# A change to a kernel

A Trainium2 kernel in raw Bass. Each change is traced through the code before it is run; then its result is given, and at the end why.

## The inputs

The reference program's inputs, by name, type and shape:

~~~text
x: float32 [4, 512, 128]
ctx_1024: float32 [4, 77, 128]
itok_BxS_0_1023: int32 [4, 512]
itok_BxS2_0_2047: int32 [4, 77]
mask_Bx1xSxS2_if1: int32 [4, 1, 512, 77]
L0_xattn_W_out: float32 [128, 128]
L0_xattn_b_out: float32 [128]
L0_ffn_W1: float32 [8, 128, 512]
L0_ffn_b1: float32 [8, 512]
L0_ffn_W2: float32 [8, 512, 128]
L0_ffn_b2: float32 [8, 128]
L0_ffn_Wr: float32 [128, 8]
L0_ffn_br: float32 [8]
L1_xattn_W_q: float32 [128, 128]
L1_xattn_b_q: float32 [128]
L1_xattn_W_k: float32 [128, 128]
L1_xattn_b_k: float32 [128]
L1_xattn_W_v: float32 [128, 128]
L1_xattn_b_v: float32 [128]
L1_ffn_router_w: float32 [128, 8]
L1_ffn_router_b: float32 [8]
L1_ffn_sw1: float32 [128, 256]
L1_ffn_sb1: float32 [256]
L1_ffn_sw2: float32 [256, 128]
L1_ffn_sb2: float32 [128]
L1_ffn_rw1: float32 [8, 128, 256]
L1_ffn_rb1: float32 [8, 256]
L1_ffn_rw2: float32 [8, 256, 128]
L1_ffn_rb2: float32 [8, 128]
L2_xattn_q1_w: float32 [128, 128]
L2_xattn_q2_w: float32 [128, 128]
L2_xattn_kv1_w: float32 [256, 128]
L2_xattn_kv2_w: float32 [256, 128]
L2_xattn_proj_w: float32 [128, 128]
L2_xattn_proj_b: float32 [128]
L2_xattn_norm_w: float32 [128]
L2_xattn_lambda_1: float32 [1, 16, 1, 1]
L2_xattn_lambda_2: float32 [1, 16, 1, 1]
L2_ffn_Wg: float32 [128, 8]
L2_ffn_bg: float32 [8]
L2_ffn_W1: float32 [8, 128, 512]
L2_ffn_b1: float32 [8, 512]
L2_ffn_W2: float32 [8, 512, 128]
L2_ffn_b2: float32 [8, 128]
L3_xattn_Wqkv: float32 [384, 128]
L3_xattn_Wout: float32 [128, 128]
L3_xattn_b_out: float32 [128]
L3_xattn_Wgate: float32 [128, 128]
L3_xattn_b_gate: float32 [128]
L3_xattn_gamma: float32 [128]
L3_xattn_beta: float32 [128]
L3_ffn_rms_weight: float32 [128]
L3_ffn_gate_w: float32 [8, 128]
L3_ffn_w1: float32 [8, 448, 128]
L3_ffn_w2: float32 [8, 128, 448]
L3_ffn_w3: float32 [8, 448, 128]
~~~

## The kernel

This version passes the check below. Parts that the changes do not touch are left out, as marked.

~~~python
from contextlib import ExitStack
import numpy as np
import concourse.bass as bass
from concourse import mybir
F32 = mybir.dt.float32
F32R = mybir.dt.float32r
I32 = mybir.dt.int32
U32 = mybir.dt.uint32
ALU = mybir.AluOpType
ACT = mybir.ActivationFunctionType
AX = mybir.AxisListType
P = 128
B, S, K, D = 4, 512, 77, 128
# ... lines 14 to 18 left out
E = 8
# ... lines 20 to 35 left out
NVB = -(-NBLK // VB)
# ... lines 37 to 39 left out
EARLY = NT - TG
TILES = 2 * B * S // SLOTS + E - 1
FULL = {f: 2 * EARLY * P // SLOTS - E + 1 for f in ("L2f", "L3f")}
# ... lines 43 to 67 left out
FFNS = {
    "L0f": dict(experts=8, chunks=4, rows=128, gated=False, act=ACT.Gelu),
    "L1f": dict(experts=9, chunks=2, rows=128, gated=False, act=ACT.Gelu),
    "L2f": dict(experts=8, chunks=4, rows=128, gated=False, act=ACT.Gelu_apprx_tanh),
    "L3f": dict(experts=8, chunks=4, rows=112, gated=True, act=ACT.Silu),
# ... lines 73 to 75 left out
def build(nc, x_in, par_in, mask_in, w_in, out, sorted_rows_of, sorted_y, q_dram, keys_dram, gates_dram):
# ... lines 77 to 90 left out
    class Signal:
        def __init__(self, role, total):
            sm, base = roles.get(role) or (ctx.enter_context(nc.semaphore(role)), 0)
            self.sem, self.base, self.total = sm, base, total
            roles[role] = (sm, base + total)
        def at(self, n):
            return self.base + n
    def sem(name, total=1):
        return Signal(name, total)
    with ctx:
# ... lines 101 to 186 left out
        counts = sb("counts", [P, 5, E + 1])
# ... lines 188 to 190 left out
        picks = sb("picks", [P, 4, EARLY, E])
        picked = sb("picked", [P, 2, EARLY])
# ... lines 193 to 199 left out
        PS = ctx.enter_context(nc.psum_tensor("PS", [P, 8, 512], F32))
# ... lines 201 to 211 left out
        v_step = plain_sem("vector_step")
# ... lines 213 to 218 left out
            def one(self):
                self.n += 1
                return 1
# ... lines 222 to 227 left out
        def views(f):
# ... lines 229 to 233 left out
            w3 = reg[:, a:2 * a].rearrange("p (e h) -> p e h", e=n) if c["gated"] else None
            o = 2 * a if c["gated"] else a
# ... lines 236 to 271 left out
        def kv_stage(tag):
# ... lines 273 to 275 left out
            total = first_vb + (NVB if multi else 0) + (tag == "L3x")
            in_psum = total - (tag == "L0x")
            kv_psum = sem("kv_psum", in_psum)
            kv_read = sem("kv_read", total)
# ... lines 280 to 394 left out
            def vector_blocks(v, st, which):
                for i in which:
                    n, j0, j1 = first_vb + i, VB * i, min(VB * i + VB, NBLK)
                    v.wait_ge(kv_psum.sem, kv_psum.at(in_psum - total + n + 1))
# ... lines 399 to 444 left out
            return dict(parts=parts, pool=pool_ctx if tag == "L3x" else None, tensor_start=tensor_start,
                        vector_values=vector_values, vector_blocks=vector_blocks, vector_low=vector_low, keysT=keysT, kT_ready=keys_ready or (kT_ready, 1),
                        all_read=(kv_read, total))
# ... lines 448 to 691 left out
        def wide_stage(tag, q_ready, kv, nm, lead, frees, route):
# ... lines 693 to 736 left out
            def extras(n):
# ... lines 738 to 757 left out
                for kind, at in (("rows", 3), ("logits", 0), ("ranks", 1 if n == steps - 1 else 2)):
                    if route["due"](kind, n) is not None:
                        parts[at].append((kind, route["due"](kind, n)))
# ... lines 761 to 1045 left out
            def scalar(a, st):
# ... lines 1047 to 1068 left out
                for n in range(steps + 3):
# ... lines 1070 to 1077 left out
                    if route["due"]("rows", n) is not None:
                        route["scalar_rows"](a, route["due"]("rows", n), bank_of(("rows", route["due"]("rows", n))))
# ... lines 1080 to 1571 left out
                        nc.tensor.matmul(PS[:, 7, i * P:i * P + P], pc("before"), oh, start=True, stop=True)
# ... lines 1573 to 1738 left out
        def sparse_route(tag, x_ready):
# ... lines 1740 to 1742 left out
            full = FULL[tag]
            late_banks = {"L2f": (6, 7, 6, 7), "L3f": (0, 1, 2, 3)}[tag]
            last_part = len(parts) - 1
            step_of = {
                "L2f": dict(statistics=(8, 14, 20, 26), apply=(9, 15, 21), rows=(9, 15, 21), logits=(10, 16, 22), read=(10, 16, 22),
                            choose=(10, 16, 22), second=(11, 17, 22), ranks=(12, 18, 23), place=(13, 19, 23)),
                "L3f": dict(statistics=(6, 10, 14, 18), apply=(7, 11, 15), logits=(8, 12, 16), read=(9, 13, 17),
                            choose=(13, 17), second=(13, 17), ranks=(13, 17), place=(14, 18)),
            }[tag]
            def due(step, u):
                return step_of[step].index(u) if u in step_of[step] else None
# ... lines 1754 to 1769 left out
            totals_psum = sem("totals", 1)
# ... lines 1771 to 1773 left out
            gates_ready = sem("gates", 1)
            full_ready = sem("full_tile_places", 1 if full else 0)
            full_scattered = sem("full_rows_scattered", 16 * 2 * EARLY if full else 0)
            scattered = sem("rows_scattered", 16 * 2 * (NT - EARLY if full else NT))
            ranks_bank = {}
            def logits_group(u):
                return due("logits", u)
            def ranks_part(u):
                return due("ranks", u)
# ... lines 1783 to 1795 left out
            def tensor_ranks(pe, part, bank):
# ... lines 1797 to 1800 left out
                place = PS[:, bank, 0:2 * n]
                nc.tensor.matmul(place, pc("before"), onehots[:, :, t0:t1, :], start=True, stop=False)
                nc.tensor.matmul(place, pc("ones"), earlier_sum[:, :, t0:t1, :], start=False, stop=False)
                nc.tensor.matmul(place[:, 0:n], pc("ones"), earlier_sum[:, 1, t0:t1, :], start=False, stop=False)
                last = nc.tensor.matmul(place[:, n:2 * n], pc("ones"), earlier_sum[:, 0, t0 + 1:t1 + 1, :], start=False, stop=True)
                if tag == "L2f":
                    within = PS[:, bank, 2 * n:4 * n]
                    nc.tensor.matmul(within, pc("before"), onehots[:, :, t0:t1, :], start=True, stop=False)
                    last = nc.tensor.matmul(within, pc("ones"), earlier_sum[:, :, t0:t1, :], start=False, stop=True)
                if t1 == EARLY:
                    last = nc.tensor.matmul(PS[:, bank, 256:256 + 2 * E], pc("ones"), earlier_sum[:, :, EARLY, :], start=True, stop=True)
# ... lines 1812 to 1877 left out
            def choose_second(v, st, part):
# ... lines 1879 to 1884 left out
                if part == 0:
                    nc.vector.memset(earlier_sum[:, :, 0, :], 0.0).then_inc(v_step, st.one())
                    if t1 == 2 * TG:
                        oh = onehots[:, :, 0:t1, :].rearrange("p a (h j) e -> p a h j e", h=2)
                        total = earlier_sum[:, :, 1:t1 + 1, :].rearrange("p a (h j) e -> p a h j e", h=2)
                        nc.vector.tensor_copy(total[:, :, :, 0, :], oh[:, :, :, 0, :]).then_inc(v_step, st.one())
                        v.wait_ge(v_step, st.n)
                        for j in range(1, TG):
                            nc.vector.tensor_tensor(total[:, :, :, j, :], total[:, :, :, j - 1, :], oh[:, :, :, j, :], ALU.add)\
                                .then_inc(v_step, st.one())
                            v.wait_ge(v_step, st.n)
                        nc.vector.tensor_tensor(total[:, :, 1, :, :], total[:, :, 1, :, :],
                                                total[:, :, 0, TG - 1, :].unsqueeze(2).to_broadcast([P, 2, TG, E]), ALU.add)\
# ... lines 1898 to 1907 left out
            def place(v, st, part, bank):
# ... lines 1909 to 1929 left out
            def vector_middle(v, st, u):
                if due("statistics", u) is not None:
                    statistics(v, st, due("statistics", u))
# ... lines 1933 to 1935 left out
            def vector_step_first(v, st, n, bank_of):
                if due("place", n) in (0, 1):
                    place(v, st, due("place", n), bank_of(("ranks", due("place", n))))
            def vector_inside(v, st, n):
                if due("apply", n) is not None:
                    apply(v, st, due("apply", n))
            def vector_step(v, st, n, bank_of):
                if n == 0:
                    ids = rows[:, :, :, D].bitcast(U32)
                    nc.vector.tensor_copy(ids, pc("row_ids").rearrange("p (a t) -> p a t", a=2)).then_inc(ids_ready.sem, 1)
                if due("read", n) is not None:
                    read_logits(v, st, due("read", n), bank_of(("logits", due("read", n))))
                if due("choose", n) is not None:
                    choose(v, st, due("choose", n))
                if due("second", n) is not None:
                    choose_second(v, st, due("second", n))
                if due("place", n) == 2:
                    place(v, st, 2, bank_of(("ranks", 2)))
                    full_table(v, st)
                if due("statistics", n) is not None:
                    statistics(v, st, due("statistics", n))
            def vector_between(v, st, u):
                if due("apply", u) is not None:
                    apply(v, st, due("apply", u))
            def vector_start(v, st, u, bank_of):
                if due("read", u) is not None:
                    read_logits(v, st, due("read", u), bank_of(("logits", due("read", u))))
                if due("choose", u) is not None:
                    choose(v, st, due("choose", u))
                if due("second", u) is not None:
# ... lines 1966 to 1971 stand in the diff
                n = 2 if tag == "L3f" else 1
                p.wait_ge(var_ready.sem, var_ready.at(g + 1))
                nc.gpsimd.tensor_tensor(rstd[:, 0:n, c], vare[:, 0:n, c],
                                        mhalf[:, 0:n * width].rearrange("p (n t) -> p n t", n=n), ALU.pow).then_inc(rstd_ready.sem, 1)
            def pool_scatter(p, part, which):
                t0, t1 = parts[part]
                n = t1 - t0
                p.wait_ge(emptied[tag], 16 * (E + 1))
                p.wait_ge(ids_ready.sem, ids_ready.at(1))
                p.wait_ge(second_ready.sem, second_ready.at(groups_before(t1)))
                p.wait_ge(places_ready.sem, places_ready.at(part + 1))
                for k in which:
                    i, t = k // n, t0 + k % n
                    nc.gpsimd.indirect_dma_start(sorted_x, bass.IndirectOffsetOnAxis(ap=row_at[:, i * NT + t:i * NT + t + 1], axis=0),
                                                 rows[:, i, t, :], None).then_inc((full_scattered if full and t < EARLY else scattered).sem, 16)
            def pool_tile(p, st, t):
                g, left = divmod(t - 8, TG)
                if left == 0 and 0 <= g < 2:
                    pool_power(p, g)
            def pool_tail(p):
                pool_scatter(p, 0, range(0, 4))
                pool_power(p, 2)
                pool_scatter(p, 0, range(4, 16))
            def late_tensor(pe):
                tensor_rows(pe, late, late_banks[0])
                tensor_logits(pe, late, late_banks[1])
                late_ranks(pe)
            def late_ranks(pe):
                tensor_ranks(pe, last_part, late_banks[2])
                nc.tensor.matmul(PS[:, late_banks[3], 0:2 * E], pc("ones"), earlier_sum[:, :, NT, :], start=True, stop=True)\
                    .then_inc(totals_psum.sem, 1)
            def late_scalar(a, st):
                scalar_rows(a, late, late_banks[0])
                scalar_gates(a)
            def scalar_gates(a):
                a.wait_ge(gap_ready.sem, gap_ready.at(1))
                nc.scalar.activation(gate[:, 2, :], gate[:, 2, :], ACT.Exp).then_inc(exp_ready.sem, 1)
            def late_choose(v, st):
                read_logits(v, st, late, late_banks[1])
                choose(v, st, last_part)
                choose_second(v, st, last_part)
                nc.vector.tensor_tensor(gate[:, 2, :], top[:, 1, :], top[:, 0, :], ALU.subtract).then_inc(gap_ready.sem, 1)
# ... lines 2014 to 2025 stand in the diff
                                        pc("earlier").rearrange("p (e k) -> p e k", e=E + 1), ALU.mult).then_inc(v_step, st.one())
                v.wait_ge(v_step, st.n)
                nc.vector.tensor_reduce(start, sums, AX.X, ALU.add).then_inc(v_step, st.one())
                v.wait_ge(v_step, st.n)
            def tile_list(v, st, start, gap, first, n, ready, out):
                passed = compared[:, 0:n * E].rearrange("p (i e) -> p i e", e=E)
                expert, place_of = tile_sums[:, 0, 0:n], tile_sums[:, 1, 0:n]
                nc.vector.tensor_tensor(passed, start[:, 1:E + 1].unsqueeze(1).to_broadcast([P, n, E]),
                                        pc("tile_number")[:, 0:n].unsqueeze(2).to_broadcast([P, n, E]), ALU.is_le).then_inc(v_step, st.one())
                v.wait_ge(v_step, st.n)
                nc.vector.tensor_reduce(expert, passed[:, :, 0:E - 1], AX.X, ALU.add).then_inc(v_step, st.one())
                v.wait_ge(v_step, st.n)
                nc.vector.tensor_tensor(passed, passed, gap.unsqueeze(1).to_broadcast([P, n, E]), ALU.mult).then_inc(v_step, st.one())
                v.wait_ge(v_step, st.n)
                nc.vector.tensor_reduce(place_of, passed, AX.X, ALU.add).then_inc(v_step, st.one())
                v.wait_ge(v_step, st.n)
                if first is None:
                    nc.vector.scalar_tensor_tensor(place_of, pc("tile_number")[:, 0:n], float(SLOTS), place_of, ALU.mult, ALU.add).then_inc(v_step, st.one())
                else:
                    nc.vector.tensor_tensor(place_of, first, place_of, ALU.add).then_inc(v_step, st.one())
                v.wait_ge(v_step, st.n)
                nc.vector.tensor_copy(out, tile_sums[:, :, 0:n]).then_inc(ready.sem, 1)
            def full_table(v, st):
                part = [t1 for _, t1 in parts].index(EARLY)
                v.wait_ge(ranks_psum.sem, ranks_psum.at(part + 1))
                total = PS[:, ranks_bank[part], 256:256 + 2 * E].rearrange("p (a e) -> p a e", a=2)
                n_rows, n_full, gap, start = counts[:, 0, 0:E], counts[:, 1, 0:E], counts[:, 2, 0:E], counts[:, 3, :]
                nc.vector.tensor_copy(counts[:, 4, 0:E], total[:, 0, :]).then_inc(v_step, st.one())
                v.wait_ge(v_step, st.n)
                nc.vector.scalar_tensor_tensor(n_rows, total[:, 1, :], -float(SLOTS), counts[:, 4, 0:E], ALU.add, ALU.add).then_inc(v_step, st.one())
                v.wait_ge(v_step, st.n)
                pairs = compared[:, 0:E * E].rearrange("p (e k) -> p e k", e=E)
                nc.vector.tensor_tensor(pairs, n_rows.unsqueeze(2).to_broadcast([P, E, E]),
                                        pc("thresholds").rearrange("p (e k) -> p e k", e=E), ALU.is_ge).then_inc(v_step, st.one())
                v.wait_ge(v_step, st.n)
                nc.vector.tensor_reduce(n_full, pairs, AX.X, ALU.add).then_inc(v_step, st.one())
                v.wait_ge(v_step, st.n)
                nc.vector.tensor_scalar(gap, n_full, -float(SLOTS), float(REGION), ALU.mult, ALU.add).then_inc(v_step, st.one())
                sums_over_experts(v, st, n_full, start)
                tile_list(v, st, start, gap, None, full, full_ready, full_at[:, :, :])
                nc.vector.tensor_scalar(start, start, float(full), None, ALU.min).then_inc(v_step, st.one())
                nc.vector.memset(taken[:, E:E + 1], 0.0).then_inc(v_step, st.one())
                v.wait_ge(v_step, st.n)
                nc.vector.tensor_tensor(taken[:, 0:E], start[:, 1:E + 1], start[:, 0:E], ALU.subtract).then_inc(v_step, st.one())
                v.wait_ge(v_step, st.n)
                nc.vector.tensor_scalar(region_gap[:, :], taken[:, 1:E + 1], float(SLOTS), float(REGION), ALU.mult, ALU.add).then_inc(v_step, st.one())
                nc.vector.tensor_scalar(tile_from[:, :], pc("tile_number"), taken[:, 0:1], float(SLOTS), ALU.add, ALU.mult).then_inc(v_step, st.one())
                v.wait_ge(v_step, st.n)
            def tile_table(v, st):
                v.wait_ge(totals_psum.sem, totals_psum.at(1))
                total = PS[:, late_banks[3], 0:2 * E].rearrange("p (a e) -> p a e", a=2)
                n_rows, n_tiles, gap, start = counts[:, 0, 0:E], counts[:, 1, 0:E], counts[:, 2, 0:E], counts[:, 3, :]
                nc.vector.tensor_copy(counts[:, 4, 0:E], total[:, 0, :]).then_inc(v_step, st.one())
                v.wait_ge(v_step, st.n)
                nc.vector.tensor_tensor(n_rows, counts[:, 4, 0:E], total[:, 1, :], ALU.add).then_inc(v_step, st.one())
                v.wait_ge(v_step, st.n)
                pairs = compared[:, 0:E * E].rearrange("p (e k) -> p e k", e=E)
                nc.vector.tensor_tensor(pairs, n_rows.unsqueeze(2).to_broadcast([P, E, E]),
                                        pc("thresholds").rearrange("p (e k) -> p e k", e=E), ALU.is_gt).then_inc(v_step, st.one())
                v.wait_ge(v_step, st.n)
                nc.vector.tensor_reduce(n_tiles, pairs, AX.X, ALU.add).then_inc(v_step, st.one())
                v.wait_ge(v_step, st.n)
                if full:
                    nc.vector.scalar_tensor_tensor(gap, n_tiles, -float(SLOTS), region_gap[:, :], ALU.mult, ALU.add).then_inc(v_step, st.one())
                    nc.vector.tensor_tensor(n_rows, n_tiles, taken[:, 0:E], ALU.subtract).then_inc(v_step, st.one())
                    v.wait_ge(v_step, st.n)
                    sums_over_experts(v, st, n_rows, start)
                    tile_list(v, st, start, gap, tile_from[:, 0:TILES - full], TILES - full, tiles_ready, tile_at[:, :, 0:TILES - full])
                else:
                    nc.vector.tensor_scalar(gap, n_tiles, -float(SLOTS), float(REGION), ALU.mult, ALU.add).then_inc(v_step, st.one())
                    sums_over_experts(v, st, n_tiles, start)
                    tile_list(v, st, start, gap, None, TILES, tiles_ready, tile_at[:, :, :])
            def gates(v, st):
                v.wait_ge(exp_ready.sem, exp_ready.at(1))
                ratio, w1, w2, work = gate[:, 2, :], gate[:, 0, :], gate[:, 1, :], gate[:, 3, :]
                nc.vector.tensor_scalar(work, ratio, 1.0, None, ALU.add).then_inc(v_step, st.one())
                v.wait_ge(v_step, st.n)
                if tag == "L3f":
                    nc.vector.reciprocal(w1, work).then_inc(v_step, st.one())
                    v.wait_ge(v_step, st.n)
                    nc.vector.tensor_tensor(w2, ratio, w1, ALU.mult).then_inc(gates_ready.sem, 1)
                    return
                nc.vector.reciprocal(work, work).then_inc(v_step, st.one())
                all_second = compared[:, 0:NT * E].rearrange("p (t e) -> p t e", e=E)
                nc.vector.tensor_tensor(all_second, onehots[:, 1, :, :],
                                        counts[:, 4, 0:E].unsqueeze(1).to_broadcast([P, NT, E]), ALU.mult).then_inc(v_step, st.one())
                v.wait_ge(v_step, st.n)
                nc.vector.tensor_reduce(w1, all_second, AX.X, ALU.add).then_inc(v_step, st.one())
                v.wait_ge(v_step, st.n)
                nc.vector.tensor_tensor(rank_in[:, 1, :], rank_in[:, 1, :], w1, ALU.add).then_inc(v_step, st.one())
                v.wait_ge(v_step, st.n)
                nc.vector.tensor_scalar(rank_in[:, :, :], rank_in[:, :, :], float(CAPACITY), None, ALU.is_lt).then_inc(v_step, st.one())
                nc.vector.tensor_tensor(w2, ratio, work, ALU.mult).then_inc(v_step, st.one())
                v.wait_ge(v_step, st.n)
                nc.vector.tensor_tensor(w1, work, rank_in[:, 0, :], ALU.mult).then_inc(v_step, st.one())
                v.wait_ge(v_step, st.n)
                nc.vector.tensor_tensor(w2, w2, rank_in[:, 1, :], ALU.mult).then_inc(gates_ready.sem, 1)
            def late_pool(p, st):
                pool_scatter(p, 1, range(2))
                pool_power(p, late)
                pool_scatter(p, 1, range(2, 2 * TG))
            def late_scatter(p):
                pool_scatter(p, last_part, range(2 * (parts[-1][1] - parts[-1][0])))
            return dict(logits_group=logits_group, ranks_part=ranks_part, rows_read=rows_read, logits_read=logits_read,
                        ranks_read=ranks_read, tensor_rows=tensor_rows, tensor_logits=tensor_logits, tensor_ranks=tensor_ranks,
                        scalar_rows=scalar_rows, vector_start=vector_start, vector_between=vector_between, vector_middle=vector_middle, vector_step=vector_step, vector_step_first=vector_step_first, vector_inside=vector_inside, due=due, pool_power=pool_power, pool_scatter=pool_scatter,
                        pool_tile=pool_tile, pool_tail=pool_tail, late=dict(tensor=late_tensor, scalar=late_scalar, vector=late_vector, pool=late_pool),
                        late_apply=lambda v, st: apply(v, st, late), late_rows=lambda pe: tensor_rows(pe, late, late_banks[0]),
                        late_logits=lambda pe: tensor_logits(pe, late, late_banks[1]), late_ranks=late_ranks,
                        late_turned=lambda a: rows_turned(a, late, late_banks[0]), late_copied=lambda a: rows_copied(a, late), scalar_gates=scalar_gates,
                        late_choose=late_choose, late_place=late_place, tile_table=tile_table, gates=gates,
                        late_power=lambda p: pool_power(p, late), late_scatter=late_scatter,
                        full_ready=full_ready, full_scattered=full_scattered,
                        tiles_ready=tiles_ready, gates_ready=gates_ready, scattered=scattered)
        def sparse_stage(tag, ro, kv=None, after_nm=None, keys=None, before=None):
            kv_parts = kv["parts"] if kv else {}
            def kv_part(engine, step, *args):
                f = kv_parts.get(engine, {}).get(step)
                if f:
                    f(*args)
            full = FULL[tag]
            late_inside = tag == "L2f"
            edge = full if late_inside else 0
            c = FFNS[tag]
            chunks, rows, act, gated = c["chunks"], c["rows"], c["act"], c["gated"]
            hid = chunks * rows
            mats = 2 if gated else 1
            halves = (halves_3 if gated else halves_2)[:, :].rearrange("p (b m u h) -> p b m u h", b=2, m=mats, u=2)
            sorted_x = sorted_rows_of[tag]
            x_slots, y_slots, pack_slots, y_back = tile_rows[tag], tile_out[tag], packs[tag], returned[tag]
            y_bank, x_bank = (6, 7) if gated else (4, 3)
            h_banks = (0, 1, 2) if gated else (0, 1, 2, 5)
            n_banks = len(h_banks)
            per_pack = [len(range(i, TILES, 4)) for i in range(4)]
            per_rows = [len(range(i, TILES, 8)) for i in range(8)]
            pack_loaded = [sem(f"pack_loaded{i}", 16 * per_pack[i]) for i in range(4)]
            x_slot_loaded = [sem(f"x_slot_loaded{i}", 16 * per_rows[i]) for i in range(8)]
            y_scattered = [sem(f"y_scattered{i}", 32 * per_pack[i]) for i in range(4)]
            y_back_loaded = [sem(f"group_loaded{g}", 32) for g in range(NG)]
            second_scaled = sem("second_scaled", NG)
            xT_psum = sem("tile_xT_psum", TILES)
            xT_up = sem("upper_half", TILES)
            xT_low = sem("lower_half", TILES)
            w_up_ready = sem("weights_upper", TILES)
            w_low = [sem(f"tile_w_lower{m}", TILES) for m in range(mats)]
            h_psum = sem("tile_h_psum", TILES * chunks)
            s_ready = sem("tile_silu", TILES * chunks if gated else 0)
            h_ready = sem("tile_h_gated" if gated else "tile_h", TILES * chunks)
            y_psum = sem("tile_y_psum", TILES)
            y_ready = sem("tile_y_biased" if not gated else "tile_y", TILES)
            residual = sem("moe_residual", NT if gated else 0)
# ... lines 2177 to 2181 left out
                return pack_slots[0:rows, i % 4, mats * hid:mats * hid + chunks * D].rearrange("p (c d) -> p c d", c=chunks)
            def biases(i):
                at = mats * hid + chunks * D
                return pack_slots[:, i % 4, at:at + chunks], pack_slots[:, i % 4, at + chunks:at + chunks + D]
            def y_rows(i, g):
                return sorted_y[i * NT * P:(i + 1) * NT * P, :].rearrange("(p t) d -> p t d", t=NT)[:, TG * g:TG * g + TG, :]
            def sync(sp):
                SPE = mybir.EngineType.SP
                def load_pack(i):
                    if i >= 4:
                        sp.wait_ge(y_ready.sem, y_ready.at(i - 3))
                    sp.dma_start(pack_slots[:, i % 4, :], w_in[tag][0][:, bass.ds(experts[i], 1), :].rearrange("p o c -> p (o c)"))\
                        .then_inc(pack_loaded[i % 4].sem, 16)
                def load_rows(i):
                    if i >= 8:
                        sp.wait_ge(y_scattered[i % 4].sem, y_scattered[i % 4].at(32 * (i // 4 - 1)))
                    sp.dma_start(x_slots[:, i % 8, :, :], sorted_x[bass.ds(starts[i], SLOTS), :].rearrange("(j p) c -> p j c", p=P))\
                        .then_inc(x_slot_loaded[i % 8].sem, 16)
                experts, starts = {}, {}
                def load_places(i0, i1):
                    at, ready, n0 = (full_at, ro["full_ready"], 0) if i0 < full else (tile_at, ro["tiles_ready"], full)
                    for kind, where, most in ((0, experts, E - 1), (1, starts, SORTED - SLOTS)):
                        got = values(at[0:1, kind, i0 - n0:i1 - n0], SPE, most, sp, ready)
                        where.update(zip(range(i0, i1), got))
                if full:
                    done, n_done = before["products"]
                    sp.wait_ge(done.sem, done.at(n_done))
                    load_places(0, 2)
# ... lines 2210 to 2221 stand in the diff
                        for i in range(full, full + 2):
                            load_pack(i)
                    sp.wait_ge(ro["scattered"].sem, ro["scattered"].at(16 * 2 * (NT - EARLY)))
                    for i in range(full, full + 2):
                        load_rows(i)
                    if not late_inside:
                        for i in range(full, full + 2):
                            load_pack(i)
                    load_places(full + 2, full + 4)
                    first = full + 2
                else:
                    load_places(0, 2)
                    for i in range(2):
                        load_pack(i)
                    load_places(2, 4)
                    sp.wait_ge(ro["scattered"].sem, ro["scattered"].at(16 * 2 * NT))
                    for i in range(2):
                        load_rows(i)
                    for i in range(2, 4):
                        load_pack(i)
                        load_rows(i)
                    load_places(4, 6)
                    first = 4
                for i in range(first, first + 2):
                    load_rows(i)
                for i in range(first, TILES):
                    if (i - first) % 2 == 0 and i + 2 < TILES:
                        load_places(i + 2, min(i + 4, TILES))
                    load_pack(i)
# ... lines 2251 to 2256 left out
            def tensor(pe):
# ... lines 2258 to 2291 left out
                if late_inside:
                    ro["late_rows"](pe)
                turn(0)
                if late_inside:
                    ro["late_logits"](pe)
                turn(1)
                hidden(0)
                if late_inside:
                    ro["late_ranks"](pe)
# ... lines 2301 to 2311 left out
            def scalar(a, st):
                def upper(i):
# ... lines 2314 to 2316 left out
                    scale = pc("L3f_rms") if gated else 1.0
# ... lines 2318 to 2326 left out
                def activate(i):
                    for k in range(chunks):
                        n = i * chunks + k
                        a.wait_ge(h_psum.sem, h_psum.at(n + 1))
                        if gated:
# ... lines 2332 to 2341 left out
                if late_inside:
                    ro["late_turned"](a)
                upper(0)
                if late_inside:
                    ro["late_copied"](a)
                upper(1)
                activate(0)
                for i in range(TILES):
# ... lines 2350 to 2356 left out
                    if i == edge - 1:
                        if late_inside:
                            ro["scalar_gates"](a)
# ... lines 2360 to 2364 left out
                    if gated:
# ... lines 2366 to 2374 left out
                a.wait_ge(ro["gates_ready"].sem, ro["gates_ready"].at(1))
# ... lines 2376 to 2380 left out
            def vector(v, st):
                def lower(i):
                    v.wait_ge(xT_up.sem, xT_up.at(i + 1))
                    up, low = xT_slots[:, i % 2, 0, :].bitcast(F32), xT_slots[:, i % 2, 1, :]
                    if gated:
# ... lines 2386 to 2394 left out
                def multiply(i):
                    for k in range(chunks):
                        n = i * chunks + k
                        v.wait_ge(s_ready.sem, s_ready.at(n + 1))
                        if k == 0 and i >= 2:
                            v.wait_ge(y_psum.sem, y_psum.at(i - 1))
                        nc.vector.tensor_tensor(hT[0:rows, i % 2, k, 0:SLOTS], gact[0:rows, n % 3, :],
                                                PS[0:rows, 3 + n % 3, 0:SLOTS], ALU.mult).then_inc(h_ready.sem, 1)
                def residual_scales():
                    nc.vector.tensor_scalar(scales[:, 0, :], rstd[:, 0, :], 1.0, None, ALU.add).then_inc(v_step, st.one())
                    nc.vector.tensor_tensor(scales[:, 1, :], mv[:, :, 0], rstd[:, 0, :], ALU.mult).then_inc(v_step, st.one())
                    v.wait_ge(v_step, st.n)
                def scale_residual(t):
                    nc.vector.tensor_scalar(X[:, t, :], X[:, t, :], scales[:, 0, t:t + 1], scales[:, 1, t:t + 1], ALU.mult, ALU.subtract)\
                        .then_inc(residual.sem, 1)
                lower_weights(0)
                lower_weights(1)
                if late_inside:
                    ro["late_apply"](v, st)
                lower(0)
                if late_inside:
                    ro["late_choose"](v, st)
                lower(1)
                if late_inside:
                    ro["late_place"](v, st)
                if gated:
                    multiply(0)
                for i in range(TILES):
                    if i + 2 < TILES:
# ... lines 2424 to 2433 stand in the diff
                        scale_residual(i - 3)
                    if not gated:
                        v.wait_ge(y_psum.sem, y_psum.at(i + 1))
                        if i >= 4:
                            v.wait_ge(y_scattered[i % 4].sem, y_scattered[i % 4].at(32 * (i // 4)))
                        nc.vector.tensor_tensor(y_slots[:, i % 4, :, :], PS[:, y_bank, 0:2 * D].rearrange("p (j d) -> p j d", j=2),
                                                biases(i)[1].unsqueeze(1).to_broadcast([P, 2, D]), ALU.add).then_inc(y_ready.sem, 1)
                    if i == edge - 1:
                        lower_weights(edge)
# ... lines 2443 to 2450 stand in the diff
                    for g in range(NG):
                        combine(v, st, g)
            def combine(v, st, g):
                c = slice(TG * g, TG * g + TG)
                v.wait_ge(y_back_loaded[g].sem, y_back_loaded[g].at(32))
                for t in range(TG * g, TG * g + TG):
                    nc.vector.scalar_tensor_tensor(X[:, t, :], y_back[:, 0, t, :], gate[:, 0, t:t + 1], X[:, t, :],
                                                   ALU.mult, ALU.add).then_inc(v_step, st.one())
                v.wait_ge(v_step, st.n)
                v.wait_ge(second_scaled.sem, second_scaled.at(g + 1))
                nc.vector.tensor_tensor(X[:, c, :], X[:, c, :], y_back[:, 1, c, :], ALU.add).then_inc(x_done.sem, TG)
            def pool(p, st):
                def lower_weights(i):
                    if gated:
                        p.wait_ge(w_up_ready.sem, w_up_ready.at(i + 1))
                        nc.gpsimd.tensor_tensor(halves[:, i % 2, 0, 1, :], firsts(i)[0], halves[:, i % 2, 0, 0, :].bitcast(F32),
                                                ALU.subtract).then_inc(w_low[0].sem, 1)
                if late_inside:
                    ro["late_power"](p)
                lower_weights(0)
                lower_weights(1)
                ro["late_scatter"](p)
                for i in range(TILES):
                    if i + 2 < TILES and i + 2 not in (edge, edge + 1):
                        lower_weights(i + 2)
                    p.wait_ge(y_ready.sem, y_ready.at(i + 1))
                    for j in range(2):
                        at = x_slots[:, i % 8, j, D:D + 1].bitcast(U32)
                        nc.gpsimd.indirect_dma_start(sorted_y, bass.IndirectOffsetOnAxis(ap=at, axis=0), y_slots[:, i % 4, j, :], None,
# ... lines 2480 to 2489 left out
        def ffn_stage(tag, nm, ro, kv=None, after_nm=None):
# ... lines 2491 to 2495 left out
            upper_ready, logits_read, x_first = nm["upper_ready"], ro["logits"], ro["x_first"]
# ... lines 2497 to 2499 left out
            n_e, chunks, rows, gated = c["experts"], c["chunks"], c["rows"], c["gated"]
# ... lines 2501 to 2503 left out
            h_ready = sem("h_gated" if gated else "h", steps * chunks)
# ... lines 2505 to 2509 left out
            if gated:
# ... lines 2511 to 2526 left out
            def sync(sp):
                if not n_turned:
                    return
                sp.wait_ge(ro["wT_ready"].sem, ro["wT_ready"].at(NG))
                sp.dma_start(gates_dram[0:n_e, :], qb[0:n_e, :]).then_inc(gates_stored.sem, 16)
                sp.wait_ge(ro["b2_psum"].sem, ro["b2_psum"].at(NG))
# ... lines 2533 to 2539 left out
            banks = 2 if gated else 4
            def hidden_of(pe, n, ks=range(chunks)):
# ... lines 2542 to 2547 left out
                for k in ks:
# ... lines 2549 to 2551 left out
                    for m in range(2 if gated else 1):
# ... lines 2553 to 2558 left out
            def tensor(pe):
# ... lines 2560 to 2563 left out
                def output(n):
                    e = n // NG
                    if n % NG == 0:
                        pe.wait_ge(w_loaded[tag][w_third(tag, e)], 48 if gated else 32)
# ... lines 2568 to 2603 left out
                if not ahead:
                    nm["tensor"](pe, ro["tensor"])
                    pe.wait_ge(upper_ready.sem, upper_ready.at(NG))
                    hidden(0)
                elif tag == "L0f":
# ... lines 2609 to 2612 left out
                    ro["tensor"](pe, 2)
                    ro["tensor"](pe, 3)
                    pe.wait_ge(upper_ready.sem, upper_ready.at(NG))
                else:
                    next_transposes(1, 7)
                    hidden(0)
                    ro["tensor"](pe, 1)
# ... lines 2620 to 2622 left out
                    ro["tensor"](pe, 2)
                    ro["tensor"](pe, 3)
                    pe.wait_ge(upper_ready.sem, upper_ready.at(NG))
                for n in range(steps):
# ... lines 2627 to 2639 left out
                    if n == 1:
                        ro["tensor_b2"](pe)
# ... lines 2642 to 2648 left out
            def scalar(a, st):
                if tag == "L0f":
                    a.wait_ge(par_in_2, 16)
                if not ahead:
                    ro["scalar"](a, st)
                for i in range(steps * chunks):
# ... lines 2655 to 2662 left out
                    if ahead and n == 2 and k == 0:
                        ro["scalar"](a, st)
                    if n == 3 and k == 0:
                        ro["scalar_b2"](a, st)
# ... lines 2667 to 2669 left out
                    if gated:
# ... lines 2671 to 2679 left out
            def vector(v, st):
# ... lines 2681 to 2690 left out
                early = [(0, k) for k in range(chunks)] if gated else []
# ... lines 2692 to 2695 left out
                ro["vector"](v, st, middle)
                while early:
                    middle()
                v.wait_ge(ro["w_ready"].sem, ro["w_ready"].at(1))
# ... lines 2700 to 2725 left out
                for n in range(steps):
# ... lines 2727 to 2735 left out
                    if n == 2:
                        v.wait_ge(y_used.sem, y_used.at(2 * TG))
                        ro["vector_first"](v)
                        v.wait_ge(x_first.sem, x_first.at(NG))
                    if gated and n + 1 < steps:
# ... lines 2741 to 2754 left out
            def split_weights(p, st, e):
                p.wait_ge(w_loaded[tag][w_third(tag, e)], 48 if gated else 32)
                if e >= 2:
                    p.wait_ge(h_psum.sem, h_psum.at(chunks * NG * (e - 1)))
                ws = [w1, w3] if gated else [w1]
# ... lines 2760 to 2839 left out
        def after(sm, base=0):
# ... lines 2841 to 2850 left out
        for layer in range(4):
# ... lines 2852 to 3003 left out
            if layer < 2:
                nm = norm_stage(tag, x_ready, before="attention")
                next_norm.update(nm)
                ro = route_stage(tag, nm["ready"])
                if tag == "L0f":
                    add(dict(pool=ro["pool_clear"]))
                ff = ffn_stage(tag, nm, ro, kv, norm_after_ffn)
                dense_syncs.append(ff["sync"])
                next_norm.update(route_tensor=ro["tensor"], lower=ff["lower"], hidden=ff["hidden"], split_weights=ff["split_weights"])
# ... lines 3013 to 3052 left out
def bilinear(n_in, n_out):
# ... lines 3054 to 3059 left out
    total = w.sum(axis=0, keepdims=True)
    w = np.where(np.abs(total) > 1000.0 * np.finfo(np.float32).eps, w / np.where(total != 0, total, 1), 0)
# ... lines 3062 to 3087 left out
    before = np.arange(P)[:, None] < np.arange(P)[None, :]
# ... lines 3089 to 3182 left out
~~~

## The check

Each version is built for the chip and then run in the instruction-level simulator with its race detector on. The run must end, and the outputs must be finite and agree with the reference within bounds. A version can fail by a data race, a semaphore race, a deadlock, NaN or inf, wrong values, a read of memory that it has not written, or a refusal by the build. The simulator fills memory that was never written with NaN and refuses most reads of bytes that still belong to an earlier tile. The race detector takes semaphore waits and drains, with what follows from them, as order. Queue order serves between TensorE's matmuls and transposes, except in the row-tile case below; on another engine it does not order a compute instruction's write after an earlier compute instruction's read, whatever the distance. It also counts as data races, when nothing orders them, two engines on one PSUM bank and 32-partition quadrant, reads included; two matmuls from different row tiles of one tiling mode into one bank and quadrant; and two Pool instructions in which different Q7 cores both read or both write the same 16 partitions, the cores being counted from each operand's start partition. A wait on an engine's compute instruction covers its earlier compute instructions. Most reads of SBUF or PSUM bytes last written under another tensor's name are refused, padding included.

## Change 1, to the kernel above

~~~diff
--- before.py
+++ after.py
@@ -1966,6 +1966,8 @@
                     choose_second(v, st, due("second", u))
                 if due("place", u) is not None:
                     place(v, st, due("place", u), bank_of(("ranks", due("place", u))))
+                    if parts[due("place", u)][1] == EARLY:
+                        full_table(v, st)
             def pool_power(p, g):
                 c = slice(*groups[g])
                 width = groups[g][1] - groups[g][0]
@@ -2014,12 +2016,9 @@
             def late_place(v, st):
                 place(v, st, last_part, late_banks[2])
             def late_vector(v, st):
-                full_table(v, st)
                 apply(v, st, late)
                 late_choose(v, st)
                 late_place(v, st)
-                tile_table(v, st)
-                gates(v, st)
             def sums_over_experts(v, st, n_tiles, start):
                 sums = compared[:, 0:(E + 1) * E].rearrange("p (e k) -> p e k", e=E + 1)
                 nc.vector.tensor_tensor(sums, n_tiles.unsqueeze(1).to_broadcast([P, E + 1, E]),
@@ -2210,12 +2209,10 @@
                     for i in range(2):
                         load_pack(i)
                     load_places(2, full)
-                    for i in range(2, 4):
-                        load_pack(i)
                     sp.wait_ge(ro["full_scattered"].sem, ro["full_scattered"].at(16 * 2 * EARLY))
                     for i in range(full):
                         load_rows(i)
-                    for i in range(4, full):
+                    for i in range(2, full):
                         load_pack(i)
                     load_places(full, full + 2)
                     if late_inside:
@@ -2424,10 +2421,12 @@
                         if i + 2 not in (edge, edge + 1):
                             lower(i + 2)
                             lower_weights(i + 2)
-                    if late_inside and i == 1:
+                    if not gated and i == 1:
                         ro["tile_table"](v, st)
                     if gated and i + 1 < TILES:
                         multiply(i + 1)
+                    if gated and i == 1:
+                        ro["tile_table"](v, st)
                     if gated and i == 2:
                         residual_scales()
                     if gated and 0 <= i - 3 < NT:
@@ -2443,8 +2442,7 @@
                         lower_weights(edge + 1)
                         lower(edge)
                         lower(edge + 1)
-                        if late_inside:
-                            ro["gates"](v, st)
+                        ro["gates"](v, st)
                     kv_part("vector", i, v, st)
                 if gated:
                     v.wait_ge(residual.sem, residual.at(NT))
~~~

### Trace

1. Hunks in order.
 - `vector_start`: after `place`, calls `full_table` when the part ends at EARLY. Touches `compared`, `counts`, `taken`, `region_gap`, `tile_from`, `full_at`, `full_ready`, and columns 256:272 of the ranks bank.
 - `late_vector`: loses `full_table`, `tile_table` and `gates`.
 - Sparse `sync`: packs 2 and 3 move behind the `full_scattered` wait.
 - Sparse `vector`: `tile_table` at i == 1 for both tags. L2f keeps its position; for L3f it comes after `multiply(2)`. It touches PSUM bank `late_banks[3]`, `totals_psum` and `tiles_ready`.
 - Sparse `vector`: `gates` under `if i == edge - 1:` loses its `late_inside` condition. It touches `exp_ready`, `gate` and `gates_ready`.

2. Constants. `y_slots[:, i % 4, j, :]` with j in 0, 1 and `PS[:, y_bank, 0:2 * D]` give SLOTS = 256. NT = 16 and TG = 4 give EARLY = 12. FULL = 2*12*128/256 - 8 + 1 = 5 and TILES = 16 + 7 = 23. L3f has `gated=True` and chunks = 4. `late_inside = tag == "L2f"`, so edge is 5 for L2f and 0 for L3f.

3. Hunk 1. For L3f `place=(14, 18)`; the definition of `parts` is left out, but two early parts fit, so the table would be built at u = 18. Is the totals region already written? `full_table` waits `ranks_psum.at(part + 1)`, and the totals matmul under `if t1 == EARLY` is the last of that group. The previous call stood later, in `late_vector`, so moving it earlier does not lengthen the bank's use. `taken`, `region_gap` and `tile_from` are written with a `v_step` wait at the end, before `tile_table` reads them on the same engine. Whether L2f reaches `vector_start` at u = 23 too depends on left-out calls. This place shows no fault.

4. Hunk 3. Does pack 4 or a later wait stall? `load_pack(4)` waits `y_ready.at(1)`, which needs tile 0: row load 0 and pack 0 are issued before it. Packs 2 and 3 have no slot wait. `load_places(5, 7)` waits `tiles_ready`, incremented by vector at i == 1. Reaching i == 1 needs `lower(3)`, `lower_weights(3)` and `multiply(2)`: rows 0..4 and packs 0..3 are all issued first. No cycle arises here.

5. L2f part of hunk 4. `not gated and i == 1` is true for L2f exactly where `late_inside and i == 1` was. It is unchanged, with totals in bank 7; h banks are 0, 1, 2, 5, y is 4 and x is 3, so bank 7 is not among them.

6. L3f part of hunk 4. `late_banks` for L3f is (0, 1, 2, 3), and `late_ranks` writes the totals to `PS[:, 3, 0:16]`. The stage's banks are y 6, x 7, h (0, 1, 2), and `multiply` reads `PS[0:rows, 3 + n % 3, 0:SLOTS]`, that is banks 3, 4, 5. Does the totals row survive until its new read?

7. By hand for L3f: before the loop `multiply(0)` reads n = 0..3, so bank 3 at n = 0 and n = 3. At i = 0 `multiply(1)` reads n = 4..7 (bank 3 at n = 6). At i = 1 `multiply(2)` reads n = 8..11 (bank 3 at n = 9). Only then does `tile_table` read `PS[:, 3, 0:16]`. The products for n = 0, 3, 6, 9 must have been written there by TensorE over columns 0:256, rows 0..111. The totals were overwritten by n = 0 already, for `multiply(0)` waits `s_ready` and reads product data from that place. Previously `late_vector` read the totals before any `multiply`. No moved line copies the totals out earlier.

8. Is the read at least ordered against the next product? The n = 12 product (tile 3, chunk 0) goes to bank 3 again. The slot reuse can only hinge on the consumption of n = 9, whose `h_ready` is incremented by `multiply(2)`, before `tile_table`. The inputs of tile 3 on the vector side come from `lower(3)` and `lower_weights(3)`, both issued at i = 1 ahead of `tile_table`. The exact waits in `hidden` are left out, but `tile_table` increments only `v_step`, internal to vector, and `tiles_ready`, which sync awaits for places 5 and 6. Among the printed lines nothing TensorE needs for the n = 12 product follows that read. `v.wait_ge(totals_psum.sem, totals_psum.at(1))` is satisfied long before and orders only the totals matmul and the TensorE instructions before it ahead of the read. So VectorE's reads of bank 3 at columns 0:16 and TensorE's write of n = 12 in bank 3 are unordered. The Trainium skill's PSUM page states that a TensorE write and a VectorE access on one bank and quadrant collide, whatever the columns.

9. Further effect: the counts become product values, so `tile_at` would hold wrong places for tiles 5 to 22. Sync's register reads could then go out of range, but that comes after the bad PSUM read.

10. Hunk 5. For L3f edge - 1 = -1, and the loop runs i = 0..22, so `gates` is never called in this stage. `late_vector` no longer calls it. `scalar` later has `a.wait_ge(ro["gates_ready"].sem, ro["gates_ready"].at(1))`, and only `gates` increments that signal. `combine` also needs `second_scaled`. L3f would hang after its tile loop unless a left-out call exists; an L3f call there would have duplicated the old one.

11. For L2f i = 4 equals edge - 1, so `gates` runs as before with `scalar_gates` on the other engine. Nothing changes there.

12. Weighing: two faults, both in L3f. The hang from the missing `gates` is certain on the printed lines but is met only after 23 tiles. The bank 3 conflict is met around the third tile's multiply, before any stall, and does not depend on schedule because the detector goes by ordering. The forecast is a data race on PSUM bank 3; the hang is the main alternative, should the left-out waits of `hidden` order that access.

Verdict before the run: it fails with a data race (chance of passing: 2 in 100).

### Result

The version failed with a data race.

~~~text
PsumBankConflict: PSUM bank conflict (core 0): DVE READ(PS) and the earlier PE WRITE(PS) both use PSUM bank 3, partitions 0-31, and nothing orders them: the earlier instruction is PE instruction #4104 and engine DVE is only synchronized with PE instructions through #4088.
Prior Instruction I-7509 :  PE Matmult out=[dt.float32@PS_set+1536:[[4096, 112], [1, 256]]] in=[dt.float32r@q2_up0_set+512:[[2048, 128], [1, 256]], dt.float32r@halves_30_set+3136:[[3584, 128], [1, 112]]] start_tensor_calc=False stop_tensor_calc=True tile_size=(128, 128) tile_position=(0, 0)  update:S[tile_h_psum]++1
Current Instruction I-11489 : DVE TensorCopy wait:S[totals]>=2 out=[dt.float32@counts_set+36:[[45, 128], [1, 8]]] in=[dt.float32@PS_set+1536:[[4096, 128], [1, 8]]]  update:S[vector_step]++1
Prior Instruction Traceback:
  File 
~~~

## Trying a fix

Steps 6 to 8 found it: I-11489 (`S[totals]>=2`) reads L3f's totals in bank 3, unordered with product I-7509, PE #4104; sync reaches #4088. This repair takes totals out before products, which rotate through bank 3, and supplies step 10's missing `gates`.

~~~diff
--- before.py
+++ after.py
@@ -2020,4 +2020,5 @@
                 late_choose(v, st)
                 late_place(v, st)
+                total_rows(v, st)
             def sums_over_experts(v, st, n_tiles, start):
                 sums = compared[:, 0:(E + 1) * E].rearrange("p (e k) -> p e k", e=E + 1)
@@ -2071,11 +2072,14 @@
                 nc.vector.tensor_scalar(tile_from[:, :], pc("tile_number"), taken[:, 0:1], float(SLOTS), ALU.add, ALU.mult).then_inc(v_step, st.one())
                 v.wait_ge(v_step, st.n)
-            def tile_table(v, st):
+            def total_rows(v, st):
                 v.wait_ge(totals_psum.sem, totals_psum.at(1))
                 total = PS[:, late_banks[3], 0:2 * E].rearrange("p (a e) -> p a e", a=2)
+                nc.vector.tensor_copy(counts[:, 4, 0:E], total[:, 0, :]).then_inc(v_step, st.one())
+                v.wait_ge(v_step, st.n)
+                nc.vector.tensor_tensor(counts[:, 0, 0:E], counts[:, 4, 0:E], total[:, 1, :], ALU.add).then_inc(v_step, st.one())
+            def tile_table(v, st):
+                if tag == "L2f":
+                    total_rows(v, st)
                 n_rows, n_tiles, gap, start = counts[:, 0, 0:E], counts[:, 1, 0:E], counts[:, 2, 0:E], counts[:, 3, :]
-                nc.vector.tensor_copy(counts[:, 4, 0:E], total[:, 0, :]).then_inc(v_step, st.one())
-                v.wait_ge(v_step, st.n)
-                nc.vector.tensor_tensor(n_rows, counts[:, 4, 0:E], total[:, 1, :], ALU.add).then_inc(v_step, st.one())
                 v.wait_ge(v_step, st.n)
                 pairs = compared[:, 0:E * E].rearrange("p (e k) -> p e k", e=E)
@@ -2428,4 +2432,5 @@
                     if gated and i == 1:
                         ro["tile_table"](v, st)
+                        ro["gates"](v, st)
                     if gated and i == 2:
                         residual_scales()
~~~

For L3f both PSUM reads return to `late_vector`, ahead of `lower(0)` on VectorE, so the products likely wait behind them as in the passing kernel. For L3f the table then reads the totals only from `counts`, and `gates` runs once per tag. The main risk is a left-out line that reuses `counts` or `compared`, or a stage that needs L3f's places before the second tile; L2f's same position for the table makes either unlikely. Chance of passing: 83 in 100.

The patched version passed the check.

The passing run confirms that the totals are read in order and that the gated stage ends. The patch cures the fault; it was not run on a chip. It gives up only part of the move: for L3f the two short PSUM reads stay ahead of the tile loop, while the table and `gates` run at `i == 1`. The order before the products rests on the left-out caller of `late_vector` and the left-out waits of `hidden`, as the forecast's "likely" allows. The added `gates` call was not tested alone.

## Why change 1 failed

The check's bank and quadrant rule decides: a VectorE read and a TensorE write there need an order even at disjoint columns. A wait on `totals_psum` covers the read's own producer and the TensorE instructions before it, not the later products. The passing kernel was protected by calling `tile_table` inside `late_vector`, before the products.

The second fault has its own rule: a waited signal needs an increment, and L3f had lost its only `gates` call.

A chip would read wrong totals (not run): products overwrite the totals on partitions 0 to 111 even without simultaneous access, and the PSUM page of the Trainium skill says a colliding TensorE write and VectorE read raise `PSUM_COLLISION` and mostly return wrong data.

The trace in hindsight. The forecast of the trace was right. Steps 6 to 8 decided it, and they hold.

Step 8 rested on the left-out waits of `hidden`; the message settles that doubt for the failing version by showing the missing order. Step 3 rested on left-out `parts` and callers, and step 10 allowed for an unseen call of `gates`.

The second fault, L3f never calling `gates` because edge - 1 = -1, follows from the printed lines; its hang was not run.

To carry over. When a PSUM read moves later into a loop, list every bank that the loop's matmuls rotate through before and around the new place, check that none of their writes replaces the read's bytes first, and check that waits order the read with every write of its bank and quadrant; a wait on the original producer does not order the later writes.
